# A change to a kernel

A Trainium2 kernel in raw Bass. Each change is traced through the code before it is run; then its result is given, and at the end why.

## The inputs

From the reference program:

~~~python
kernel_name = 'mk_vit_tower_cls_d1_tok_img2048_r4_5ffa75'
~~~

The reference program's inputs, by name, type and shape:

~~~text
x: float32 [8, 256, 64, 2]
cls_tok: float32 [1, 1, 512]
L0_tok_log_dt: float32 [256]
L0_tok_B_ri: float32 [256, 64, 2]
L0_tok_inv_A_real: float32 [256, 64]
L0_tok_A_imag: float32 [256, 64]
L0_attn_c_attn_w: float32 [576, 512]
L0_attn_c_attn_b: float32 [576]
L0_attn_c_proj_w: float32 [512, 512]
L0_attn_c_proj_b: float32 [512]
L0_ffn_router_w: float32 [32, 512]
L0_ffn_expert_bias: float32 [32]
L0_ffn_gate_w: float32 [32, 256, 512]
L0_ffn_up_w: float32 [32, 256, 512]
L0_ffn_down_w: float32 [32, 512, 256]
L0_ffn_shared_gate_w: float32 [256, 512]
L0_ffn_shared_up_w: float32 [256, 512]
L0_ffn_shared_down_w: float32 [512, 256]
~~~

## The kernel

This version passes the check below. Parts that the changes do not touch are left out, as marked.

~~~python
from contextlib import ExitStack
import numpy as np
import concourse.bass as bass
from concourse import mybir
NCH = 8
SEQ = 512
DM = 512
HD = 32
EPS = 1e-5
NEXP = 32
FF = 256
ALPHA = 7.0
NT = 17
TOKENS = 128 * (NT - 1) + NCH
SLOTS = TOKENS * 4 // 128 + NEXP
NS = SLOTS + 5
# ... lines 17 to 26 left out
    done(V.scalar_tensor_tensor(out=t, in0=k, scalar=-LN2_HI, in1=t, op0=ALU.mult, op1=ALU.add))
    done(V.scalar_tensor_tensor(out=t, in0=k, scalar=-LN2_LO, in1=t, op0=ALU.mult, op1=ALU.add))
# ... lines 29 to 35 left out
        done(V.scalar_tensor_tensor(out=k, in0=k, scalar=1 / fact[n], in1=t, op0=ALU.add, op1=ALU.mult))
    done(V.scalar_tensor_tensor(out=out, in0=k, scalar=1.0, in1=scale.bitcast(mybir.dt.float32), op0=ALU.add, op1=ALU.mult))
def ssm_stage(nc, T, H, preload):
# ... lines 39 to 48 left out
    with ExitStack() as ctx:
        sb = lambda name, shape, dt=f32: ctx.enter_context(nc.sbuf_tensor(name, shape, dt))
        sem = lambda name: ctx.enter_context(nc.semaphore(name))
# ... lines 52 to 124 left out
            def done(ins):
                steps[0] += 1
                ins.then_inc(dve_step, 1)
                dve.wait_ge(dve_step, steps[0])
# ... lines 129 to 214 left out
def attention_inputs(nc, ctx, T, H):
# ... lines 216 to 222 left out
    tiles = {n: ctx.enter_context(nc.sbuf_tensor("at_" + n, s, mybir.dt.float32)) for n, s in shapes.items()}
    loads = [(t[:], T[n].partition_broadcast(128) if n == "bo" else T[n]) for n, t in tiles.items()]
    return tuple(tiles.values()), loads + [(H[:, NT - 1, :], T["cls"].partition_broadcast(128))]
def attention_stage(nc, T, H, inputs):
    f32, bf16, fr = mybir.dt.float32, mybir.dt.bfloat16, mybir.dt.float32r
    ALU, ACT, AX = mybir.AluOpType, mybir.ActivationFunctionType, mybir.AxisListType
    KC = DM // 128
    NB = 4
    STEPS = 2 * NB
    ITERS = NCH // NB
    GROUPS = 4 * STEPS
    NK = 1 + 2 * 128
    CLS = 2 * NCH
    SCALE = float(HD) ** -0.5
# ... lines 237 to 259 left out
    with ExitStack() as ctx:
        sb = lambda name, shape, dt=f32: ctx.enter_context(nc.sbuf_tensor("at_" + name, shape, dt))
        pb = lambda name, shape, dt=f32: ctx.enter_context(nc.psum_tensor("at_" + name, shape, dt))
        sem = lambda name: ctx.enter_context(nc.semaphore("at_" + name))
        watt, wo, bias, bo, ident, maskf, selh, selv, quad = inputs
# ... lines 265 to 268 left out
        mv = sb("mv", [128, 2, 2])
        ve = sb("ve", [128, 2])
        rstd = sb("rstd", [128, 2])
# ... lines 272 to 280 left out
        xT = sb("xT", [128, KC, 128])
# ... lines 282 to 300 left out
        xn_ready = sem("xn_ready")
# ... lines 302 to 317 left out
        with nc.Block() as block:
            @block.tensor
            def _(pe):
# ... lines 321 to 337 left out
                with pe.Fori(0, ITERS) as it:
                    def project_in(b):
                        for p in range(2):
                            bank, uses = transposed(it, ("x", b, p))
# ... lines 342 to 347 left out
                        for p in range(2):
                            bank, uses = transposed(it, ("x", b, p))
# ... lines 350 to 360 left out
                        bank, uses = transposed(it, ("v", b, 0))
                        pe.wait_ge(qk_free, it * QK_USES + QK[("qkv", b, 5)] + 3)
                        pe.wait_ge(tp_free[bank], uses)
# ... lines 364 to 366 left out
                        last.then_inc(tp_full[bank], 1)
                    def scores(n, j):
                        b, p, g = n // 2, n % 2, 4 * n + j
                        for m in range(4):
                            pe.wait_ge(exp_done, it * (4 * GROUPS) + 4 * g + m + 1)
# ... lines 372 to 382 left out
                            nc.tensor.matmul(S[m][:, keys - 128:keys], identb[:], maskb[:], start=False, stop=True,
                                             skip_group_check=True).then_inc(sc_full, 1)
                    def transpose_probs(g):
                        n, j = divmod(g, 4)
                        pe.wait_ge(exp_done, it * (4 * GROUPS) + 4 * g + 8)
                        for kc in range(1 + n % 2):
                            bank, uses = transposed(it, ("p", g, kc))
                            pe.wait_ge(tp_free[bank], uses)
# ... lines 391 to 393 left out
                            last.then_inc(tp_full[bank], 1)
                        pe.wait_ge(tp_full[bank], uses)
                        pe.sem_inc(pg_read, 1)
                    def context(n):
                        b, p = n // 2, n % 2
                        bank, uses = transposed(it, ("r", n, 0))
                        pe.wait_ge(rec_ready, it * STEPS + n + 1)
                        pe.wait_ge(p0_done, it * GROUPS + 4 * n + 6)
                        pe.wait_ge(tp_free[bank], uses)
                        pe.sem_inc(turn, 1)
                        nc.tensor.transpose(tp[bank][:, 0:128], r2[:, n % 2, :], ident[:]).then_inc(tp_full[bank], 1)
# ... lines 405 to 414 left out
                        pe.wait_ge(tp_free[bank], uses + 1)
# ... lines 416 to 449 left out
            def _(act):
                A = nc.scalar
                A.copy(wh[:], watt[:]).then_inc(wh_ready, 1)
                A.copy(oh[:], wo[:]).then_inc(wh_ready, 1)
                act.wait_ge(cls_step, 1)
                A.copy(xT[:], tp[0][:].rearrange("p (k t) -> p k t", k=KC)).then_inc(act_step, 1)
# ... lines 456 to 463 left out
                A.activation(kT[:, 1, 0:1], qk[:, 0:1], ACT.Identity, bias=bias[:, 4:5]).then_inc(act_step, 1)
                A.activation(v0[:], qk[:, 128:256], ACT.Identity, bias=bias[:, 5:6]).then_inc(act_step, 1)
# ... lines 466 to 468 left out
                with act.Fori(0, ITERS) as it:
                    def evacuate(use, dst, view):
                        bank, uses = transposed(it, use)
                        if bank == 0:
                            act.wait_ge(tp_full[0], uses)
                            A.copy(dst, view(tp[0])).then_inc(tp_free[0], 1)
                    def project_in(b):
                        for p in range(2):
                            bank, uses = transposed(it, ("x", b, p))
                            act.wait_ge(tp_full[bank], uses)
                            A.copy(xh[:, :, 128 * p:128 * p + 128],
                                   tp[bank][:].rearrange("p (k t) -> p k t", k=KC)).then_inc(xh_ready, 1)
                        for m in range(6):
# ... lines 482 to 489 left out
                            if m < 4:
                                A.activation(qT[:, b % 2, m, :], src, ACT.Identity, bias=bias[:, m:m + 1],
                                             scale=SCALE).then_inc(qk_free, 1)
                            else:
                                dst = kT[:, b % 2, 1:NK] if m == 4 else vT[:]
                                A.activation(dst, src, ACT.Identity, bias=bias[:, m:m + 1]).then_inc(qk_free, 1)
                        evacuate(("v", b, 0), vtok[:, b % 2], lambda t: t[:, 0:256].rearrange("p (k d) -> p k d", k=2)[:, :, 0:HD])
                    def probs(n, j):
                        g = 4 * n + j
                        act.wait_ge(pg_read, it * GROUPS + g + 1)
                        act.wait_ge(p0_done, it * GROUPS + g + 1)
                        for m in range(4):
                            keys = 129 if n % 2 == 0 else NK
                            act.wait_ge(max_done, it * (4 * GROUPS) + 4 * g + m + 1)
# ... lines 504 to 513 left out
                    def context(n):
# ... lines 515 to 517 left out
                        A.copy(rb[:], qk[:]).then_inc(qk_free, 1)
                    def split_context(n):
                        act.wait_ge(ctx_ready, it * STEPS + n + 2)
                        A.copy(ch[:], ctxT[:]).then_inc(ch_ready, 1)
# ... lines 522 to 536 left out
            def _(dve):
# ... lines 538 to 544 left out
                def moments(tiles, count):
# ... lines 546 to 549 left out
                    for q in range(len(tiles)):
                        V.bn_aggr(mv[:, q, :], st6[:, q, :]).then_inc(aggr, 1)
                    dve.wait_ge(aggr, count)
                    dve.sem_inc(dve_turn, 1)
                    V.tensor_scalar(ve[:, 0:len(tiles)], mv[:, 0:len(tiles), 1], 1.0, EPS, ALU.mult, ALU.add).then_inc(var_ready, 1)
                def normalize(q, h):
                    V.tensor_scalar(xn[:, q, :], h, mv[:, q, 0:1], rstd[:, q:q + 1], ALU.subtract, ALU.mult).then_inc(xn_ready, 1)
# ... lines 557 to 560 left out
                V.tensor_tensor(wl[:], watt[:], wh[:].bitcast(f32), ALU.subtract).then_inc(wl_ready, 1)
# ... lines 562 to 565 left out
                V.tensor_tensor(H[:, CLS, :], H[:, CLS, :], bo[:], ALU.add).then_inc(dve_step, 1)
                dve.wait_ge(dve_step, 3)
                V.tensor_tensor(H[:, CLS, :], H[:, CLS, :], qk[:], ALU.add).then_inc(dve_step, 1)
# ... lines 569 to 572 left out
                with dve.Fori(0, ITERS) as it:
                    def evacuate(use, dst, view):
                        bank, uses = transposed(it, use)
# ... lines 576 to 580 left out
                    def batch_moments(b):
                        k = it * (2 * NB) + 2 * b
                        dve.wait_ge(xn_ready, k + 1)
                        dve.sem_inc(dve_turn, 1)
                        moments([tile(b, 0), tile(b, 1)], k + 3)
                    def rows(b):
                        k = it * (2 * NB) + 2 * b
                        dve.wait_ge(rstd_ready, it * NB + b + 2)
                        for p in range(2):
                            if b == 0:
                                dve.wait_ge(cls_step, 1)
                            else:
                                bank, uses = transposed(it, ("x", b - 1, p))
                                dve.wait_ge(tp_full[bank], uses)
                            dve.sem_inc(dve_turn, 1)
                            normalize(p, tile(b, p))
                    def first_column(g):
# ... lines 598 to 600 left out
                        dve.wait_ge(exp_done, it * (4 * GROUPS) + 4 * g + 8)
# ... lines 602 to 604 left out
                    def project_in(b):
                        for p in range(2):
                            bank, uses = transposed(it, ("x", b, p))
                            dve.wait_ge(xh_ready, it * (2 * NB) + 2 * b + p + 1)
                            part = xh[:, :, 128 * p:128 * p + 128]
                            V.tensor_tensor(xl[:, :, 128 * p:128 * p + 128],
                                            tp[bank][:].rearrange("p (k t) -> p k t", k=KC), part.bitcast(f32),
                                            ALU.subtract).then_inc(tp_free[bank], 1)
                        evacuate(("v", b, 0), vtok[:, b % 2], lambda t: t[:, 0:256].rearrange("p (k d) -> p k d", k=2)[:, :, 0:HD])
                    def maxima(n, j):
                        g = 4 * n + j
                        for m in range(4):
                            keys = 129 if n % 2 == 0 else NK
                            dve.wait_ge(sc_full, it * (4 * GROUPS) + 4 * g + m + 1)
                            dve.wait_ge(exp_done, it * (4 * GROUPS) + 4 * g + m + 1)
# ... lines 620 to 627 left out
                    def reciprocals(n):
                        dve.wait_ge(exp_done, it * (4 * GROUPS) + 16 * n + 16 + 4)
# ... lines 630 to 635 left out
                    def split_context(n):
                        dve.wait_ge(ch_ready, it * STEPS + n + 1)
                        dve.sem_inc(dve_turn, 1)
                        V.tensor_tensor(cl[:], ctxT[:], ch[:].bitcast(f32), ALU.subtract).then_inc(ctx_split, 1)
# ... lines 640 to 674 left out
            def _(pool):
                P = nc.gpsimd
# ... lines 677 to 680 left out
                P.tensor_scalar(bias[:, 0:4], bias[:, 0:4], SCALE, None, ALU.mult).then_inc(pool_step, 2)
# ... lines 682 to 684 left out
                P.tensor_tensor(ol[:], wo[:], oh[:].bitcast(f32), ALU.subtract).then_inc(wl_ready, 1)
# ... lines 686 to 689 left out
                with pool.Fori(0, ITERS) as it:
                    def rows(b):
                        for p in range(2):
                            k = it * (2 * NB) + 2 * b + p
                            pool.wait_ge(xn_ready, k + 2)
                            pool.sem_inc(pool_turn, 1)
                            h = H[:, bass.ds(k, 1), :].rearrange("q o d -> q (o d)")
                            P.tensor_tensor(h, h, bo[:], ALU.add).then_inc(hb_ready, 1)
                    def split_keys(b):
                        pool.wait_ge(qk_free, it * QK_USES + QK[("qkv", b, 5)] + 3)
                        pool.sem_inc(pool_turn, 1)
                        P.tensor_copy(qh[:, b % 2], qT[:, b % 2, :, 128:256]).then_inc(high_ready, 1)
                        P.tensor_copy(kp[:, 0], kT[:, b % 2]).then_inc(high_ready, 1)
                        pool.wait_ge(high_ready, it * (3 * NB) + 3 * b + 2)
                        pool.sem_inc(pool_turn, 1)
                        P.tensor_tensor(ql[:, b % 2], qT[:, b % 2, :, 128:256], qh[:, b % 2].bitcast(f32), ALU.subtract)
                        P.tensor_tensor(kp[:, 1], kT[:, b % 2], kp[:, 0].bitcast(f32), ALU.subtract).then_inc(high_ready, 1)
                        pool.wait_ge(high_ready, it * (3 * NB) + 3 * b + 3)
                        pool.sem_inc(pool_turn, 1)
                        for part, k_ in enumerate((kh, kl)):
                            P.tensor_tensor(k_[:, b % 2], kp[:, part].bitcast(f32).unsqueeze(1).to_broadcast([128, 4, NK + 1]),
                                            quad[:].unsqueeze(2).to_broadcast([128, 4, NK + 1]), ALU.mult).then_inc(keys_ready, 1)
# ... lines 712 to 715 left out
                        split_keys(b)
def route_stage(nc, T, H, slot_info, slot_rows):
    f32, bf16, i32, u32 = mybir.dt.float32, mybir.dt.bfloat16, mybir.dt.int32, mybir.dt.uint32
    ALU, ACT, AX = mybir.AluOpType, mybir.ActivationFunctionType, mybir.AxisListType
    KC = DM // 128
# ... lines 721 to 728 stand in the diff
        sb = lambda name, shape, dt=f32: ctx.enter_context(nc.sbuf_tensor("rt_" + name, shape, dt))
        sem = lambda name: ctx.enter_context(nc.semaphore("rt_" + name))
        ident = sb("ident", [128, 128])
        upf = sb("upf", [128, 128])
        upper = sb("upper", [128, 128], bf16)
        onesb = sb("onesb", [128, 128], bf16)
        iota = sb("iota", [128, 128])
        rowid = sb("rowid", [128, 1])
        isrow = sb("isrow", [128, 1])
        rw = sb("rw", [128, KC, NE])
        eb = sb("eb", [128, NE])
        sgu = sb("sgu", [128, KC, 2 * FF])
        sdn = sb("sdn", [128, FC, DM])
        mhalf = sb("mhalf", [128, 1])
        zero = sb("zero", [128, DM + NE])
        st6 = sb("st6", [128, NT, 6])
        mv = sb("mv", [128, NT, 2])
        ve = sb("ve", [128, NT])
        rstd = sb("rstd", [128, NT])
# ... lines 748 to 754 stand in the diff
        top = sb("top", [128, NT, 8])
        topi = sb("topi", [128, NT, 8], u32)
        topf = sb("topf", [128, NT, 8])
        pick = sb("pick", [128, NT, 4, NE], bf16)
        mask = sb("mask", [128, NT, NE], bf16)
        tsum = sb("tsum", [128, NT, 1])
        cnt = sb("cnt", [128, 6, NE])
        cnti = sb("cnti", [128, NE], i32)
        pos = sb("pos", [128, NT, 4])
        posi = sb("posi", [128, 3, NT * 4], i32)
# ... lines 765 to 782 stand in the diff
        tab, rowp = bank[6], bank[7]
        in_ready, w_ready, zero_done, x2_done, acc_done = (sem(n) for n in ("in_ready", "w_ready", "zero_done", "x2_done", "acc_done"))
# ... lines 785 to 791 stand in the diff
        gu_full, gu_taken, gate_ready, silu_ready, act_ready = (sem(n) for n in ("gu_full", "gu_taken", "gate_ready", "silu_ready", "act_ready"))
        y_full, y_taken, down_done = sem("y_full"), sem("y_taken"), sem("down_done")
        info_ready, row_full, rank_read = sem("info_ready"), sem("row_full"), sem("rank_read")
        with nc.Block() as block:
            @block.sync
            def _(sp):
                for dst, name in ((ident[:], "ident"), (upf[:], "upper"), (iota[:], "iota"), (rowid[:], "rowid"), (isrow[:], "isrow")):
                    sp.dma_start(dst, T[name]).then_inc(in_ready, 16)
                sp.dma_start(rw[:], T["router"]).then_inc(in_ready, 16)
# ... lines 801 to 805 left out
                sp.dma_start(T["acc"][TOKENS:TOKENS + 128, :], zero[:, 0:DM]).then_inc(zero_done, 16)
                sp.wait_ge(probs_ready, 1)
                for t in range(NT):
                    n = 128 if t < CLS else TOKENS - 128 * CLS
                    sp.dma_start(T["x2"][128 * t:128 * t + n, :], xa[0:n, t, :]).then_inc(x2_done, 16)
                for t in range(NT):
                    n = 128 if t < CLS else TOKENS - 128 * CLS
                    sp.wait_ge(y_taken, t + 1)
                    sp.dma_start(T["acc"][128 * t:128 * t + n, :], H[0:n, t, :]).then_inc(acc_done, 16)
                sp.wait_ge(zero_done, 32)
                sp.wait_ge(x2_done, 16 * NT)
                sp.wait_ge(acc_done, 16 * NT)
            @block.tensor
            def _(pe):
                M = nc.tensor.matmul
# ... lines 821 to 827 stand in the diff
                            last = nc.tensor.transpose(tx[t % 2][:, 128 * kc:128 * kc + 128],
                                                       xa[:, t, 128 * kc:128 * kc + 128], ident[:])
# ... lines 830 to 858 stand in the diff
                    n = 128 * len(tiles)
                    if q:
                        pe.wait_ge(gu_taken, q)
                    for m in range(2 * FC):
                        for kc in range(KC):
                            last = M(gu[m][:, 0:n], sgu[:, kc, 128 * m:128 * m + 128],
                                     xT[:, kc, 128 * tiles[0]:128 * tiles[0] + n], start=(kc == 0), stop=(kc == KC - 1))
                    last.then_inc(gu_full, 1)
                def down(q):
                    pe.wait_ge(act_ready, q + 1)
                    for k, t in enumerate(GROUPS[q]):
                        if t >= 2:
                            pe.wait_ge(y_taken, t - 1)
                        for c in range(FC):
                            last = M(yb[t % 2][:], actT[q % 2][:, c, 128 * k:128 * k + 128], sdn[:, c, :],
                                     start=(c == 0), stop=(c == FC - 1))
                        last.then_inc(y_full, 1)
                    pe.wait_ge(y_full, GROUPS[q][-1] + 1)
                    pe.sem_inc(down_done, 1)
                def table(tiles):
                    for t in tiles:
                        pe.wait_ge(rowsel_ready, t + 1)
                        pe.wait_ge(slotsel_ready, t + 1)
# ... lines 882 to 888 stand in the diff
                gate_up(2)
                pe.wait_ge(mask_ready, 1)
                flat = mask[:].rearrange("p t e -> p (t e)")
                M(rank[0][:], upper[:], flat[:, 0:512], start=True, stop=False, skip_group_check=True)
                for d in range(1, NT - 1):
                    M(rank[0][:, NE * d:512], onesb[:], flat[:, 0:512 - NE * d], start=False, stop=(d == NT - 2),
                      skip_group_check=True)
                M(rank[1][:, 0:NE], upper[:], mask[:, NT - 1, :], start=True, stop=False, skip_group_check=True)
                for t in range(NT - 1):
                    M(rank[1][:, 0:NE], onesb[:], mask[:, t, :], start=False, stop=(t == NT - 2), skip_group_check=True)
                for t in range(NT):
                    last = M(rank[1][:, NE:2 * NE], onesb[:], mask[:, t, :], start=False, stop=(t == NT - 1),
                             skip_group_check=True)
                last.then_inc(rank_full, 1)
# ... lines 903 to 915 stand in the diff
                             skip_group_check=True)
                last.then_inc(row_full, 1)
# ... lines 918 to 946 stand in the diff
                steps = [0]
                def done(ins):
                    steps[0] += 1
                    ins.then_inc(dve_step, 1)
                    dve.wait_ge(dve_step, steps[0])
# ... lines 952 to 957 left out
                def moments(part):
                    for t in part:
                        V.bn_stats(st6[:, t, :], H[:, t, :]).then_inc(dve_step, 1)
                    steps[0] += len(part)
                    dve.wait_ge(dve_step, steps[0])
                    for t in part:
                        V.bn_aggr(mv[:, t, :], st6[:, t, :]).then_inc(dve_step, 1)
                    steps[0] += len(part)
                    dve.wait_ge(dve_step, steps[0])
# ... lines 967 to 976 stand in the diff
                    if k >= 1:
                        normalize(k - 1)
                dve.wait_ge(in_ready, 7 * 16)
                V.tensor_copy(upper[:], upf[:])
                def clipped(q):
                    n = 128 * len(GROUPS[q])
                    dve.wait_ge(gu_full, q + 1)
                    if q:
                        dve.wait_ge(silu_ready, q)
                    for c in range(FC):
                        last = V.tensor_scalar(gc[:, c, 0:n], gu[c][:, 0:n], -ALPHA, ALPHA, ALU.max, ALU.min)
                    last.then_inc(gate_ready, 1)
                    for c in range(FC):
                        last = V.tensor_scalar(uc[:, c, 0:n], gu[FC + c][:, 0:n], -ALPHA, ALPHA, ALU.max, ALU.min)
                    last.then_inc(gu_taken, 1)
                    dve.wait_ge(gu_taken, q + 1)
# ... lines 993 to 1013 stand in the diff
                exponential(V, done, e, e, s, p, scale)
                done(V.tensor_scalar(s, e, 2.0, None, ALU.add))
                done(V.reciprocal(s2, s))
                done(V.tensor_tensor(s, e, s2, ALU.mult))
# ... lines 1018 to 1031 left out
                done(V.tensor_tensor(w[0][:], score[:], eb[:].unsqueeze(1).to_broadcast([128, NT, NE]), ALU.add))
# ... lines 1033 to 1043 left out
                for k in range(4):
                    V.tensor_tensor(pick[:, :, k, :], iota[:, 0:NE].unsqueeze(1).to_broadcast([128, NT, NE]),
                                    topf[:, :, k:k + 1].to_broadcast([128, NT, NE]), ALU.is_equal).then_inc(dve_step, 1)
# ... lines 1047 to 1059 left out
                V.tensor_tensor(xa[:, :, DM:], w[1][:], tsum[:].to_broadcast([128, NT, NE]), ALU.mult).then_inc(probs_ready, 1)
# ... lines 1061 to 1063 left out
                done(V.tensor_copy(n_, rank[1][:, NE:2 * NE]))
# ... lines 1065 to 1068 left out
                for k in range(5):
                    d = 1 << k
                    V.tensor_copy(dst[:, 0:d], src[:, 0:d])
                    done(V.tensor_tensor(dst[:, d:], src[:, d:], src[:, :NE - d], ALU.add))
                    src, dst = dst, (tmp_ if dst is end_ else end_)
                end_ = src
                done(V.tensor_tensor(cnt[:, 4, :], end_, tiles_, ALU.subtract))
                done(V.tensor_scalar(cnt[:, 4, :], cnt[:, 4, :], 128.0, None, ALU.mult))
                V.tensor_tensor(w[0][:, 0:NT - 1, :], rank[0][:].rearrange("p (t e) -> p t e", e=NE),
                                cnt[:, 4, :].unsqueeze(1).to_broadcast([128, NT - 1, NE]), ALU.add)
                V.tensor_tensor(w[0][:, NT - 1, :], rank[1][:, 0:NE], cnt[:, 4, :], ALU.add).then_inc(rank_read, 1)
                dve.wait_ge(rank_read, 1)
# ... lines 1081 to 1089 left out
                V.tensor_copy(posf[:, 0].rearrange("p t k -> p (t k)"), pi(1))
                done(V.tensor_copy(posf[:, 1].rearrange("p t k -> p (t k)"), pi(2)))
                V.tensor_scalar(posf[:, 0, CLS, :], posf[:, 0, CLS, :], 1.0, isrow[:], ALU.add, ALU.mult).then_inc(dve_step, 1)
                steps[0] += 1
                dve.wait_ge(dve_step, steps[0])
                V.tensor_scalar(posf[:, 0, CLS, :], posf[:, 0, CLS, :], -1.0, None, ALU.add).then_inc(pos_ready, 1)
                dve.wait_ge(pos_ready, 1)
                V.tensor_scalar(info[:, 0, :], end_, rowid[:], None, ALU.is_le)
                done(V.tensor_scalar(info[:, 1, :], tiles_, 0.0, None, ALU.is_gt))
# ... lines 1099 to 1116 stand in the diff
                V.tensor_scalar(spare[:], rowid[:], float(TOKENS + 128), None, ALU.add).then_inc(dve_step, 1)
                steps[0] += 1
                dve.wait_ge(dve_step, steps[0])
                done(V.scalar_tensor_tensor(out=tabf[:, 2, :], in0=tabf[:, 0, :], scalar=spare[:], in1=tabf[:, 1, :],
                                            op0=ALU.mult, op1=ALU.add))
                done(V.tensor_copy(slot_rows[:], tabf[:, 2, :]))
                dve.wait_ge(row_full, 1)
                V.tensor_scalar(infor[:, 0, :], rowp[0:1, 0:128], float(NE - 1), None, ALU.min)
                done(V.tensor_scalar(infor[:, 3, :], rowp[0:1, 0:128], float(NE), None, ALU.is_lt))
# ... lines 1126 to 1139 left out
            def _(pool):
                P = nc.gpsimd
                pool.wait_ge(dve_step, 2)
                for k, part in enumerate(STATS):
                    r = slice(part[0], part[-1] + 1)
                    pool.wait_ge(var_ready, k + 1)
                    P.tensor_tensor(rstd[:, r], ve[:, r], mhalf[:].to_broadcast([128, len(part)]), ALU.pow).then_inc(rstd_ready, 1)
# ... lines 1147 to 1156 stand in the diff
    KC = DM // 128
    FC = FF // 128
    ITERS = SLOTS // UN
    WCOLS = KC * 2 * FF + FC * DM
    assert UN == WBUF and SLOTS % UN == 0
    with ExitStack() as ctx:
        sb = lambda name, shape, dt=f32: ctx.enter_context(nc.sbuf_tensor("ex_" + name, shape, dt))
        sem = lambda name: ctx.enter_context(nc.semaphore("ex_" + name))
        ident = sb("ident", [128, 128])
# ... lines 1166 to 1168 left out
        xg = [sb(f"xg{n}", [128, DM + NEXP]) for n in range(4)]
        share = sb("share", [128, 4])
        xT = [sb(f"xT{n}", [128, KC, 128]) for n in range(2)]
        gc = sb("gc", [128, FF])
        uc = sb("uc", [128, FF])
        sil = sb("sil", [128, FF])
        act_ = sb("act", [128, FF])
        actT = sb("actT", [128, FC, 128])
        ys = [sb(f"ys{n}", [128, DM]) for n in range(2)]
        pb = lambda name: ctx.enter_context(nc.psum_tensor("ex_" + name, [128, 512], f32))
        tx, ta = pb("tx"), pb("ta")
# ... lines 1180 to 1188 left out
        gu_full, gate_ready, gu_taken, silu_ready, act_ready = (sem(n) for n in ("gu_full", "gate_ready", "gu_taken", "silu_ready", "act_ready"))
# ... lines 1190 to 1196 left out
        with nc.Block() as block:
            @block.sync
            def _(sp):
                sp.dma_start(ident[:], T["ident"]).then_inc(ident_ready, 16)
# ... lines 1201 to 1220 left out
            def _(pe):
                M = nc.tensor.matmul
# ... lines 1223 to 1246 left out
                with pe.Fori(0, ITERS) as it:
                    with used(pe, it):
                        base = weights(it * UN)
                        for n in range(UN):
# ... lines 1251 to 1257 left out
                            pe.wait_ge(act_ready, s + 1)
# ... lines 1259 to 1272 left out
            def _(act):
                A = nc.scalar
# ... lines 1275 to 1277 left out
                with act.Fori(0, ITERS) as it:
                    with used(act, it):
                        for n in range(UN):
                            s = it * UN + n
                            act.wait_ge(gate_ready, s + 1)
                            A.activation(sil[:], gc[:], ACT.Silu).then_inc(silu_ready, 1)
                            act.wait_ge(ta_full, s + 1)
                            A.copy(actT[:].rearrange("p c t -> p (c t)"), ta[:, 0:FF]).then_inc(ta_taken, 1)
# ... lines 1286 to 1288 left out
                            A.activation(ys[n % 2][:], yb[n % 2][:], ACT.Copy, scale=share[:, n:n + 1]).then_inc(y_ready, 1)
            @block.vector
            def _(dve):
                V = nc.vector
                def take_rows(n, count):
                    dve.wait_ge(tx_full, count)
                    V.tensor_copy(xT[n % 2][:].rearrange("p k t -> p (k t)"), tx[:]).then_inc(tx_taken, 1)
# ... lines 1296 to 1299 left out
                with dve.Fori(0, ITERS) as it:
                    with used(dve, it):
                        for n in range(UN):
                            s = it * UN + n
                            dve.wait_ge(gu_full, s + 1)
                            V.tensor_scalar(gc[:], gu[n % 2][:, 0:FF], -ALPHA, ALPHA, ALU.max, ALU.min).then_inc(gate_ready, 1)
                            V.tensor_scalar(uc[:], gu[n % 2][:, FF:2 * FF], -ALPHA, ALPHA, ALU.max, ALU.min).then_inc(gu_taken, 1)
                            dve.wait_ge(gu_taken, s + 2)
                            dve.wait_ge(silu_ready, s + 1)
                            V.tensor_tensor(act_[:], sil[:], uc[:], ALU.mult).then_inc(act_ready, 1)
                            take_rows(n + 2, s + 3)
            @block.gpsimd
            def _(pool):
                P = nc.gpsimd
                def gather(slot, n, count):
                    P.tensor_copy(gidx[n % 4][:], slot_rows[:, bass.ds(slot, 1)]).then_inc(idx_ready, 1)
# ... lines 1316 to 1319 left out
                def take_share(slot, n):
                    expert = pool.value_load(slot_info[0:1, bass.ds(slot * 4, 1)], min_val=0, max_val=NEXP - 1)
                    P.tensor_copy(share[:, n % 4:n % 4 + 1], xg[n % 4][:, bass.ds(expert + DM, 1)]).then_inc(share_ready, 1)
                def take_rows_index(slot, n):
                    P.tensor_copy(sidx[n % 2][:], slot_rows[:, bass.ds(slot, 1)]).then_inc(sidx_ready, 1)
# ... lines 1325 to 1364 left out
def build(nc, T):
# ... lines 1366 to 1369 left out
    with ExitStack() as ctx:
        slot_info = ctx.enter_context(nc.sbuf_tensor("slot_info", [1, 4 * 128], i32))
        slot_rows = ctx.enter_context(nc.sbuf_tensor("slot_rows", [128, NS], u32))
        with nc.sbuf_tensor("H", [128, NT, DM], f32) as H:
# ... lines 1374 to 1430 left out
~~~

## The check

Each version is built for the chip and then run in the instruction-level simulator with its race detector on. The run must end, and the outputs must be finite and agree with the reference within bounds. A version can fail by a data race, a semaphore race, a deadlock, NaN or inf, wrong values, a read of memory that it has not written, or a refusal by the build. The simulator fills memory that was never written with NaN and refuses most reads of bytes that still belong to an earlier tile. The race detector takes semaphore waits and drains, with what follows from them, as order. Queue order serves between TensorE's matmuls and transposes, except in the row-tile case below; on another engine it does not order a compute instruction's write after an earlier compute instruction's read, whatever the distance. It also counts as data races, when nothing orders them, two engines on one PSUM bank and 32-partition quadrant, reads included; two matmuls from different row tiles of one tiling mode into one bank and quadrant; and two Pool instructions in which different Q7 cores both read or both write the same 16 partitions, the cores being counted from each operand's start partition. A wait on an engine's compute instruction covers its earlier compute instructions. Most reads of SBUF or PSUM bytes last written under another tensor's name are refused, padding included.

## Change 1, to the kernel above

~~~diff
--- before.py
+++ after.py
@@ -721,8 +721,9 @@
     FC = FF // 128
     CLS = NT - 1
     GROUPS = [list(range(t, min(t + 4, NT))) for t in range(0, NT, 4)]
-    STATS = [range(t, min(t + 6, NT)) for t in range(0, NT, 6)]
-    SB = 6
+    STATS = [range(0, 2)] + [range(t, t + 5) for t in range(2, NT, 5)]
+    SB = 12
+    HALF = 8
     TERMS = 8
     NE = NEXP
     with ExitStack() as ctx:
@@ -748,7 +749,6 @@
         spare = sb("spare", [128, 1])
         xa = sb("xa", [128, NT, DM + NE])
         xT = sb("xT", [128, KC, NT * 128])
-        lT = sb("lT", [NE, 512])
         L = sb("L", [128, NT, NE])
         w = [sb(f"w{k}", [128, NT, NE]) for k in range(4)]
         score = sb("score", [128, NT, NE])
@@ -765,18 +765,18 @@
         posf = sb("posf", [128, 2, NT, 4])
         rowsel = sb("rowsel", [128, SB, 4, 128], bf16)
         slotsel = sb("slotsel", [128, SB, 4, 2, NS], bf16)
-        eqs = sb("eqs", [128, 4, NS])
+        eqs = [sb(f"eqs{n}", [128, 4, 4, NS], bf16) for n in range(2)]
+        nmr = sb("nmr", [128, NT])
         info = sb("info", [128, 3, NE])
         infoc = sb("infoc", [128, 2])
         infor = sb("infor", [1, 5, 128])
         infoi = sb("infoi", [1, 128], i32)
         tabf = sb("tabf", [128, 3, NS])
-        sil = sb("sil", [128, FC, 512])
         gc = sb("gc", [128, FC, 512])
         uc = sb("uc", [128, FC, 512])
         actT = [sb(f"actT{n}", [128, FC, 512]) for n in range(2)]
         bank = [ctx.enter_context(nc.psum_tensor(f"rt_p{k}", [128, 512], f32)) for k in range(8)]
-        tx, lg, lt = bank[0:2], bank[2], bank[3]
+        tx, lg = bank[0:2], bank[2:4]
         gu = bank[0:4]
         rank = bank[6:8]
         yb = bank[4:6]
@@ -785,7 +785,8 @@
         dve_step = sem("dve_step")
         var_ready, rstd_ready, xn_ready = sem("var_ready"), sem("rstd_ready"), sem("xn_ready")
         tx_full, tx_taken = sem("tx_full"), sem("tx_taken")
-        lg_full, lg_taken, lt_full, lt_taken = sem("lg_full"), sem("lg_taken"), sem("lt_full"), sem("lt_taken")
+        lg_full, lg_taken = sem("lg_full"), sem("lg_taken")
+        shift_ready, xa_ready, eq_ready, eq_read = sem("shift_ready"), sem("xa_ready"), sem("eq_ready"), sem("eq_read")
         sp_ready, root_ready = sem("sp_ready"), sem("root_ready")
         probs_ready, mask_ready, rank_full = sem("probs_ready"), sem("mask_ready"), sem("rank_full")
         pos_ready, rowsel_ready, slotsel_ready, table_used = sem("pos_ready"), sem("rowsel_ready"), sem("slotsel_ready"), sem("table_used")
@@ -821,7 +822,7 @@
                 pe.wait_ge(in_ready, 7 * 16)
                 def transpose_rows(q):
                     for t in GROUPS[q]:
-                        pe.wait_ge(xn_ready, t + 1)
+                        pe.wait_ge(xa_ready if t % 2 else xn_ready, t // 2 + 1)
                         if t >= 2:
                             pe.wait_ge(tx_taken, t - 1)
                         for kc in range(KC):
@@ -830,29 +831,20 @@
                         last.then_inc(tx_full, 1)
                 def logits(q):
                     tiles = GROUPS[q]
-                    n = 128 * len(tiles)
                     pe.wait_ge(tx_taken, tiles[-1] + 1)
-                    if q:
-                        pe.wait_ge(lg_taken, q)
-                    for kc in range(KC):
-                        last = M(lg[0:NE, 0:n], rw[:, kc, :], xT[:, kc, 128 * tiles[0]:128 * tiles[0] + n],
-                                 start=(kc == 0), stop=(kc == KC - 1))
+                    if q >= 2:
+                        pe.wait_ge(lg_taken, q - 1)
+                    for k, t in enumerate(tiles):
+                        for kc in range(KC):
+                            last = M(lg[q % 2][:, NE * k:NE * k + NE], xT[:, kc, 128 * t:128 * t + 128], rw[:, kc, :],
+                                     start=(kc == 0), stop=(kc == KC - 1), skip_group_check=True)
                     last.then_inc(lg_full, 1)
-                def transpose_logits(q):
-                    pe.wait_ge(lg_taken, q + 1)
-                    if q:
-                        pe.wait_ge(lt_taken, q)
-                    for k in range(len(GROUPS[q])):
-                        last = nc.tensor.transpose(lt[:, NE * k:NE * k + NE], lT[:, 128 * k:128 * k + 128], ident[0:NE, 0:NE])
-                    last.then_inc(lt_full, 1)
-                for q in range(len(GROUPS) + 2):
+                for q in range(len(GROUPS) + 1):
                     if q < len(GROUPS):
                         transpose_rows(q)
-                    if q >= 2:
-                        transpose_logits(q - 2)
-                    if 1 <= q <= len(GROUPS):
+                    if q >= 1:
                         logits(q - 1)
-                pe.wait_ge(lt_taken, len(GROUPS))
+                pe.wait_ge(lg_taken, len(GROUPS))
                 pe.wait_ge(w_ready, 32)
                 def gate_up(q):
                     tiles = GROUPS[q]
@@ -882,7 +874,7 @@
                         for k in range(4):
                             last = M(tab[:, 0:2 * NS], rowsel[:, t % SB, k, :], slotsel[:, t % SB, k].rearrange("p a s -> p (a s)"),
                                      start=(t == 0 and k == 0), stop=(t == NT - 1 and k == 3))
-                        last.then_inc(table_used, 1)
+                    last.then_inc(table_used, 1)
                 gate_up(0)
                 gate_up(1)
                 down(0)
@@ -903,13 +895,12 @@
                 down(1)
                 gate_up(3)
                 down(2)
-                pe.wait_ge(rank_read, 1)
-                table(range(0, SB))
                 gate_up(4)
                 down(3)
-                table(range(SB, 2 * SB))
+                pe.wait_ge(rank_read, 1)
+                table(range(0, HALF))
                 down(4)
-                table(range(2 * SB, NT))
+                table(range(HALF, NT))
                 pe.wait_ge(info_ready, 1)
                 for k in range(2):
                     last = M(rowp[0:1, 128 * k:128 * k + 128], infoc[:, k:k + 1], ident[:], start=(k == 0), stop=True,
@@ -918,29 +909,49 @@
             @block.scalar
             def _(act):
                 A = nc.scalar
-                for q in range(len(GROUPS) + 2):
+                def normalize(t):
+                    k = [p for p, part in enumerate(STATS) if t in part][0]
+                    act.wait_ge(shift_ready, k + 1)
+                    A.activation(xa[:, t, 0:DM], H[:, t, :], ACT.Identity, bias=nmr[:, t:t + 1],
+                                 scale=rstd[:, t:t + 1]).then_inc(xa_ready, 1)
+                normalize(1)
+                for q in range(len(GROUPS) + 1):
                     if q < len(GROUPS):
                         for t in GROUPS[q]:
+                            if t % 2 == 0 and t + 3 < NT:
+                                normalize(t + 3)
                             act.wait_ge(tx_full, t + 1)
                             A.copy(xT[:, :, 128 * t:128 * t + 128],
                                    tx[t % 2][:].rearrange("p (k t) -> p k t", k=KC)).then_inc(tx_taken, 1)
-                    if q >= 2:
-                        tiles = GROUPS[q - 2]
-                        act.wait_ge(lt_full, q - 1)
+                    if q >= 1:
+                        tiles = GROUPS[q - 1]
+                        act.wait_ge(lg_full, q)
                         A.copy(L[:, tiles[0]:tiles[-1] + 1, :].rearrange("p t e -> p (t e)"),
-                               lt[:, 0:NE * len(tiles)]).then_inc(lt_taken, 1)
-                    if 1 <= q <= len(GROUPS):
-                        n = 128 * len(GROUPS[q - 1])
-                        act.wait_ge(lg_full, q)
-                        A.copy(lT[:, 0:n], lg[0:NE, 0:n]).then_inc(lg_taken, 1)
+                               lg[(q - 1) % 2][:, 0:NE * len(tiles)]).then_inc(lg_taken, 1)
+                def select_slots(g):
+                    tiles = GROUPS[g]
+                    act.wait_ge(eq_ready, g + 1)
+                    if tiles[0] >= SB:
+                        act.wait_ge(table_used, 1)
+                    t0 = tiles[0] % SB
+                    A.activation(slotsel[:, t0:t0 + len(tiles), :, 0, :], eqs[g % 2][:, 0:len(tiles)], ACT.Copy,
+                                 scale=rowid[:]).then_inc(eq_read, 1)
+                    for k, t in enumerate(tiles):
+                        A.activation(slotsel[:, t % SB, :, 1, :], eqs[g % 2][:, k], ACT.Copy, scale=float(t + 1)).then_inc(slotsel_ready, 1)
+                    act.wait_ge(eq_read, g + 1)
                 for q, tiles in enumerate(GROUPS):
                     n = 128 * len(tiles)
                     act.wait_ge(gate_ready, q + 1)
-                    A.activation(sil[:, :, 0:n], gc[:, :, 0:n], ACT.Silu).then_inc(silu_ready, 1)
+                    A.activation(gc[:, :, 0:n], gc[:, :, 0:n], ACT.Silu).then_inc(silu_ready, 1)
                     if q == 0:
                         act.wait_ge(sp_ready, 1)
                         A.activation(score[:].rearrange("p t e -> p (t e)"), w[2][:].rearrange("p t e -> p (t e)"),
                                      ACT.Sqrt).then_inc(root_ready, 1)
+                    if q == 3:
+                        for g in range(3):
+                            select_slots(g)
+                for g in range(3, len(GROUPS)):
+                    select_slots(g)
             @block.vector
             def _(dve):
                 V = nc.vector
@@ -967,10 +978,15 @@
                     V.tensor_scalar(ve[:, part[0]:part[-1] + 1], mv[:, part[0]:part[-1] + 1, 1], 1.0, EPS,
                                     ALU.mult, ALU.add).then_inc(var_ready, 1)
                 def normalize(k):
+                    part = STATS[k]
+                    r = slice(part[0], part[-1] + 1)
                     dve.wait_ge(rstd_ready, k + 1)
-                    for t in STATS[k]:
-                        V.tensor_scalar(xa[:, t, 0:DM], H[:, t, :], mv[:, t, 0:1], rstd[:, t:t + 1],
-                                        ALU.subtract, ALU.mult).then_inc(xn_ready, 1)
+                    V.scalar_tensor_tensor(out=nmr[:, r], in0=mv[:, r, 0], scalar=-1.0, in1=rstd[:, r],
+                                           op0=ALU.mult, op1=ALU.mult).then_inc(shift_ready, 1)
+                    for t in part:
+                        if t % 2 == 0:
+                            V.tensor_scalar(xa[:, t, 0:DM], H[:, t, :], mv[:, t, 0:1], rstd[:, t:t + 1],
+                                            ALU.subtract, ALU.mult).then_inc(xn_ready, 1)
                 for k in range(len(STATS) + 1):
                     if k < len(STATS):
                         moments(STATS[k])
@@ -993,21 +1009,20 @@
                     dve.wait_ge(silu_ready, q + 1)
                     if q >= 2:
                         dve.wait_ge(down_done, q - 1)
-                    V.tensor_tensor(actT[q % 2][:, :, 0:n], sil[:, :, 0:n], uc[:, :, 0:n], ALU.mult).then_inc(act_ready, 1)
+                    V.tensor_tensor(actT[q % 2][:, :, 0:n], gc[:, :, 0:n], uc[:, :, 0:n], ALU.mult).then_inc(act_ready, 1)
                 def add_shared(q, half):
                     for t in GROUPS[q][2 * half:2 * half + 2]:
                         dve.wait_ge(y_full, t + 1)
                         V.tensor_tensor(H[:, t, :], H[:, t, :], yb[t % 2][:], ALU.add).then_inc(y_taken, 1)
-                def select_slots(tiles):
-                    for t in tiles:
-                        if t >= SB:
-                            dve.wait_ge(table_used, t - SB + 1)
-                        done(V.tensor_tensor(eqs[:], iota[:, 0:NS].unsqueeze(1).to_broadcast([128, 4, NS]),
-                                             posf[:, 0, t, :].unsqueeze(2).to_broadcast([128, 4, NS]), ALU.is_equal))
-                        done(V.tensor_scalar(slotsel[:, t % SB, :, 0, :], eqs[:], rowid[:], None, ALU.mult))
-                        V.tensor_scalar(slotsel[:, t % SB, :, 1, :], eqs[:], float(t + 1), None, ALU.mult).then_inc(slotsel_ready, 1)
-                        dve.wait_ge(slotsel_ready, t + 1)
-                dve.wait_ge(lt_taken, len(GROUPS))
+                def match_slots(g):
+                    tiles = GROUPS[g]
+                    r, n = slice(tiles[0], tiles[-1] + 1), len(tiles)
+                    if g >= 2:
+                        dve.wait_ge(slotsel_ready, GROUPS[g - 2][-1] + 1)
+                        dve.wait_ge(eq_read, g - 1)
+                    V.tensor_tensor(eqs[g % 2][:, 0:n], iota[:, 0:NS].unsqueeze(1).unsqueeze(1).to_broadcast([128, n, 4, NS]),
+                                    posf[:, 0, r, :].unsqueeze(3).to_broadcast([128, n, 4, NS]), ALU.is_equal).then_inc(eq_ready, 1)
+                dve.wait_ge(lg_taken, len(GROUPS))
                 e, s, s2, p = (flat(x) for x in w)
                 scale = flat(w[2]).bitcast(i32)
                 done(V.scalar_tensor_tensor(out=e, in0=flat(L), scalar=-1.0, in1=flat(L), op0=ALU.mult, op1=ALU.min))
@@ -1099,18 +1114,19 @@
                 done(V.tensor_tensor(info[:, 2, :], info[:, 0, :], info[:, 1, :], ALU.mult))
                 V.tensor_reduce(out=infoc[:, 0:1], in_=info[:, 0, :], axis=AX.X, op=ALU.add)
                 V.tensor_reduce(out=infoc[:, 1:2], in_=info[:, 2, :], axis=AX.X, op=ALU.add).then_inc(info_ready, 1)
+                match_slots(0)
+                match_slots(1)
                 clipped(3)
                 add_shared(2, 0)
-                select_slots(range(0, SB))
                 add_shared(2, 1)
+                match_slots(2)
                 clipped(4)
                 add_shared(3, 0)
-                select_slots(range(SB, 2 * SB))
                 add_shared(3, 1)
-                select_slots(range(2 * SB, 2 * SB + 3))
+                match_slots(3)
+                match_slots(4)
                 add_shared(4, 0)
-                select_slots(range(2 * SB + 3, NT))
-                dve.wait_ge(table_used, NT)
+                dve.wait_ge(table_used, 2)
                 V.tensor_scalar(tabf[:, 0, :], tab[:, NS:2 * NS], 0.0, None, ALU.is_equal)
                 done(V.tensor_scalar(tabf[:, 1, :], tab[:, NS:2 * NS], 128.0, -128.0, ALU.mult, ALU.add))
                 done(V.tensor_tensor(tabf[:, 1, :], tabf[:, 1, :], tab[:, 0:NS], ALU.add))
@@ -1147,10 +1163,9 @@
                 pool.wait_ge(pos_ready, 1)
                 for t in range(NT):
                     if t >= SB:
-                        pool.wait_ge(table_used, t - SB + 1)
-                    for k in range(4):
-                        last = P.tensor_scalar(rowsel[:, t % SB, k, :], iota[:], posf[:, 1, t, k:k + 1], None, ALU.is_equal)
-                    last.then_inc(rowsel_ready, 1)
+                        pool.wait_ge(table_used, 1)
+                    P.tensor_tensor(rowsel[:, t % SB], iota[:].unsqueeze(1).to_broadcast([128, 4, 128]),
+                                    posf[:, 1, t, :].unsqueeze(2).to_broadcast([128, 4, 128]), ALU.is_equal).then_inc(rowsel_ready, 1)
 def expert_stage(nc, T, slot_info, slot_rows):
     f32, i32 = mybir.dt.float32, mybir.dt.uint32
     ALU, ACT = mybir.AluOpType, mybir.ActivationFunctionType
~~~

### Trace

1. Hunks in diff order.
 - STATS becomes {0,1}, {2..6}, {7..11}, {12..16}. SB goes 6 to 12, and HALF=8 is new.
 - `lT` and `sil` go. `eqs` becomes two bf16 buffers and `nmr` is added.
 - `lg` is now banks 2 and 3. `lt` and its semaphores go. `shift_ready`, `xa_ready`, `eq_ready`, `eq_read` arrive.
 - PE: transposes wait by tile parity. Logits come out token-major. `table_used` rises once per `table` call. `gate_up(4)` and `down(3)` move ahead of the table.
 - Scalar: normalizes odd tiles, copies L straight from `lg`, applies Silu in place on `gc`, writes `slotsel`.
 - Vector: `nmr`, even tiles only, `match_slots`, reordered tail.
 - Pool: one `tensor_tensor` per tile for `rowsel`.

2. Space. NS = 64+32+5 = 101. Large per-partition bytes: H 34816, xa 36992, xT 34816, `slotsel` 12*808*2 = 19392, `rowsel` 12288, `eqs` 2*3232 = 6464, sgu 8192, sdn 4096, gc+uc 8192, actT 8192, w 8704, pick 4352. The remaining printed route tensors come to 19972, and `slot_info` plus `slot_rows` to 2452. The sum is 208920. The usable figure in the Trainium skill's SBUF page is about 208 KiB, so about 3,900 remain before small padding. The growth is 14612 bytes. Allocations in the omitted lines of `build` are not printed; the printed tensors fit.

3. Statistics. Do the tiles cover 0..16? range(2,17,5) gives 2, 7, 12, each five long, so yes. `nmr` is written after `rstd_ready` k+1, from `mv` values already waited on by `dve_step`. Its inputs are both [128, len(part)]. Scalar waits `shift_ready` k+1, which carries `rstd` through the Vector wait. x*rstd + (-mean*rstd) is the same normalization.

4. Parity counts. Even tile t is the (t//2+1)th `xn_ready`. Scalar issues normalize 1, then 3 at t=0, 5 at t=2, up to 15 at t=12; 17 at t=14 is excluded. So t=15 needs `xa_ready` 8, the eighth. Can normalize(3) before the evacuation of tile 0 block? It needs `shift_ready` 2, and Vector's statistics loop waits for nothing from PE or Scalar. No cycle.

5. Readers of the odd xa tiles. The x2 DMA waits only `probs_ready`. Vector waited `lg_taken` 5 before it, and that Scalar increment comes after all odd writes. H is later overwritten by `add_shared` after `y_full`; PE had by then waited `xa_ready`. Both are ordered.

6. Logits. lhsT is xT[:, kc, 128 tokens], rhs is rw [128,32], and the output is [128,32] at columns 32k, at most 128. Each k starts with `start=True`, clearing the whole bank's bits. Does that harm the earlier k? Each sum is complete by then, and the Trainium skill's PSUM page says only bits are cleared, not data. Bank reuse: logits(2) on bank 2 waits `lg_taken` 1, issued by Scalar after evacuating tiles 4..7; those need only transposes(1) and logits(0). logits(4) waits 3. `gate_up(0)` follows `lg_taken` 5, so banks 0..3 are free.

7. In-place Silu. Scalar writes `gc` after `gate_ready` q+1, issued after the previous product on Vector, so that read is covered. Vector rewrites after `silu_ready` q.

8. Does clipped(4) overwrite `gc` and `uc` while product 3 may still be reading? The old `done` waits between them are gone, and queue order on Vector does not serve. match_slots(2) waits `slotsel_ready` 4 and `eq_read` 1, neither after product 3. clipped(4) first waits `gu_full` 5. PE issues `gate_up(4)` after `down(2)`, whose tile 10 waits `y_taken` 9. That increment is add_shared(2,0) on tile 8, issued after product 3, so it covers the product. The chain product 3, `y_taken` 9, `gu_full` 5, clipped(4) closes it. For clips 1 to 3 the intervening lines are omitted, but the `uc` operand already had the same read and rewrite points there.

9. `match_slots` shapes. Output is [128,n,4,101]; iota steps 0,0,1; posf steps 4,1,0. That is three free dimensions. The skill's raw description of tensor_tensor gives three 3-D patterns, with partitions carried separately by the channel count, so it fits. Group 4 has n=1. posf was completed at `pos_ready` 1. 0/1 in bf16 is exact.

10. `select_slots`. Copy with scale `rowid` or t+1 yields at most 127 or 17, exact in bf16. The per-tile `slotsel_ready` also covers the earlier wide activation. match_slots(2) waits slotsel 4 and eq_read 1; (3) waits 8 and 2; (4) waits 12 and 3. All match the buffer of two groups before.

11. Ring of 12. Tiles 12..15 take slots 0..3 and tile 16 slot 4. `table(range(0,8))` reads slots 0..7 and then raises `table_used` to 1, so both Scalar and Pool overwrite finished slots. The second call raises it to 2, the value Vector awaits. Bank 6 is still written only after `rank_read`.

12. Deadlock walk of the tail. Vector: match 0, 1, clipped(3), shared 8..11, match 2, clipped(4). Scalar after Silu 3 does groups 0,1,2; group 2 needs `eq_ready` 3, issued before clipped(4), then Silu 4 follows. PE `down(2)` needs `y_taken` 7..10, available. `down(3)` needs 11..14: 11 and 12 precede clipped(4), 13 and 14 follow as its tiles 12 and 13 finish. table(0..8) needs `slotsel_ready` 8, free of table_used. `down(4)` needs `y_taken` 15 from add_shared(3,1). Matches 3 and 4 need slotsel 8 and 12. Scalar group 3 needs `table_used` 1. Everything terminates.

13. Pool. `rowsel[:, t % SB]` is [128,4,128], both inputs fp32 in SBUF and the output bf16 in SBUF; each core keeps its own partitions. No PSUM operand appears.

14. Weighing. The riskiest new access is clipped(4) rewriting `gc`/`uc`; the `y_taken` wait in `down(2)` ahead of `gate_up(4)` closes it. Residual doubts are about 4 KB of space and rounding near router ties. The forecast is a pass.

Verdict before the run: it passes the check (chance of passing: 82 in 100).

### Result

The version was refused by the build.

~~~text
AssertionError: tensor_tensor on nc.gpsimd: is_equal with in0 dt.float32, in1 dt.float32 and out dt.bfloat16 has no Pool-engine datapath: with a floating-point out the Pool engine runs only pow, or add, subtract and mult on floating-point inputs (neuron-cc: NCC_IBIR766 "the Pool engine only supports pow/add/subtract/mult for float TensorTensor", or NCC_IXCG966 / NCC_IXCG083 when in0 is a 32- or 64-bit integer); use nc.vector.tensor_tensor
  line 1443, in kernel: build(nc, T)
  line 1393, in build: route_stage(nc, T, H, slot_info, slot_rows)
  line 1155, in route_stage: @block.gpsimd
  line 1167, in _: P.tensor_tensor(rowsel[:, t % SB], iota[:].unsqueeze(1).to_broadcast([128, 4, 128]),
~~~

## Trying a fix

The message places the refusal at line 1167: `P.tensor_tensor(rowsel[:, t % SB], ...)` runs `is_equal` on Pool with two float32 tensors and a bfloat16 output. For a floating-point output, Pool's tensor-tensor form accepts only pow, add, subtract and mult. The change fused four `P.tensor_scalar` comparisons into this one instruction. Step 13 checked shapes, partitions and memory, but not the operation. The repair needs a Pool form that takes the comparison: the scalar form, with the same operand dtypes, passed before the change. Restoring four calls per tile, with `rowsel_ready` on the last, keeps the count of 17 and the new `table_used` wait. The suggested Vector form would put new work and waits in that queue. The other printed Pool `tensor_tensor` calls use add, subtract, mult or pow.

~~~diff
--- before.py
+++ after.py
@@ -1165,6 +1165,7 @@
                     if t >= SB:
                         pool.wait_ge(table_used, 1)
-                    P.tensor_tensor(rowsel[:, t % SB], iota[:].unsqueeze(1).to_broadcast([128, 4, 128]),
-                                    posf[:, 1, t, :].unsqueeze(2).to_broadcast([128, 4, 128]), ALU.is_equal).then_inc(rowsel_ready, 1)
+                    for k in range(4):
+                        last = P.tensor_scalar(rowsel[:, t % SB, k, :], iota[:], posf[:, 1, t, k:k + 1], None, ALU.is_equal)
+                    last.then_inc(rowsel_ready, 1)
 def expert_stage(nc, T, slot_info, slot_rows):
     f32, i32 = mybir.dt.float32, mybir.dt.uint32
~~~

The four scalar comparisons fill the same bytes of `rowsel` and use a form that passed before. The increment on the last call covers the first three, and tiles 12 to 16 still wait for `table_used` 1. No tensor grows. The build had traced the route stage's other engines before stopping at Pool, so their instruction forms were accepted that far. A race in the reordered tail or a value error could still have been hidden; the recounted waits make a pass likely. Chance of passing: 87 in 100.

The patched version passed the check.

The pass confirms that the comparison form was the build's only objection and that the reordered tail runs clean in the check; the patched version was not run on a chip. The patch cures the fault and adds no order. It gives up the merged Pool instruction for each tile, going back to four. Vector is another place for the broadcast compare, as `match_slots` shows, with a matching wait for `table`.

## Why change 1 failed

The deciding rule comes from the build's own message: it judges a Pool instruction by its operation and dtypes together, and a comparison of two tensors is outside the float list. Before the change the compared value was `posf[:, 1, t, k:k + 1]`, a [128, 1] scalar operand, which makes a different instruction that the build accepts. The refusal comes while `build` emits Pool's block, so the simulator never starts and no ordering matters.

On a chip. The build refuses this version, so no program exists and nothing reaches a chip.

The trace in hindsight. Step 13 went wrong. It closed with "both inputs fp32 in SBUF and the output bf16 in SBUF; each core keeps its own partitions. No PSUM operand appears." That checks memory and partitions, but never tests the operation against the engine.

The printed code gave a hint. Every other printed Pool `tensor_tensor` uses `ALU.add`, `ALU.subtract`, `ALU.mult` or `ALU.pow`, and before the change Pool's only printed `is_equal` went through `tensor_scalar`. A hint is not the rule, which has to be known from the builder or the compiler.

Step 14 then named `clipped(4)` as the riskiest access and left the changed instruction form on Pool out of the weighing. The byte totals in step 2 (208920, growth 14612) and the order found in step 8 recount correctly, and the patched version, which keeps both, passed.

To carry over. When a change puts a `tensor_tensor` on Pool, for example by merging per-scalar `tensor_scalar` instructions into one broadcast, check the ALU operation together with the three dtypes for that instruction on that engine. A floating-point output there permits only pow, or add, subtract and mult on floating-point inputs, so `is_equal` is refused.
